# A change to a kernel

A Trainium2 kernel in raw Bass. Each change is traced through the code before it is run; then its result is given, and at the end why.

## The inputs

From the reference program:

~~~python
kernel_name = 'mk_gnn_resnorm_d2_gnn_r64_9df5e3'
~~~

The reference program's inputs, by name, type and shape:

~~~text
x: float32 [100000, 64]
src: int32 [25000]
dst: int32 [25000]
edge_attr_16: float32 [25000, 16]
edge_attr_3: float32 [25000, 3]
L0_gnn_W: float32 [64, 256]
L0_gnn_W_edge: float32 [16, 256]
L0_gnn_att_src: float32 [4, 64]
L0_gnn_att_dst: float32 [4, 64]
L0_gnn_att_edge: float32 [4, 64]
L0_gnn_bias: float32 [256]
L0_gnn_Wp: float32 [256, 64]
L0_gnn_bp: float32 [64]
L0_gnn_gamma: float32 [64]
L0_gnn_beta: float32 [64]
L1_gnn_Wd1: float32 [3, 64]
L1_gnn_bd1: float32 [64]
L1_gnn_g1: float32 [64]
L1_gnn_b1: float32 [64]
L1_gnn_Wd2: float32 [64, 64]
L1_gnn_bd2: float32 [64]
L1_gnn_g2: float32 [64]
L1_gnn_b2: float32 [64]
L1_gnn_W1: float32 [64, 64]
L1_gnn_W2: float32 [64, 64]
L1_gnn_W3: float32 [64, 64]
~~~

## The kernel

This version passes the check below. Parts that the changes do not touch are left out, as marked.

~~~python
import concourse.bass as bass
from concourse import mybir
from contextlib import ExitStack
N, E, F, H = 100000, 25000, 64, 4
EPS = 1e-5
BIG = 1.0e30
SKIP = 8388608.0
EXP_AND_LN = 6
COLS = 512
NODES = 2 * COLS
DENSE = -(-N // NODES)
UNITS = 50
TILES = 4 * UNITS
EP = UNITS * COLS
QR = TILES // 2
PAIRS = UNITS // 2
REAL = -(-E // COLS)
UPPER = REAL // 2
STEPS = REAL - UPPER
# ... lines 20 to 23 left out
AX = mybir.AxisListType
# ... lines 25 to 39 left out
class Unit:
    def __init__(self, i, off):
        self.i, self.off = i, off
    def back(self, n):
        return Unit(self.i, self.off - n)
    def count(self, n=1):
        return self.i * 4 + (self.off + n)
    def halves(self, n=0):
        return self.i * 2 + (self.off // 2 + n)
    def thirds(self, n=0):
        return self.off // 3 + n
    def quarters(self, n=0):
        return self.i + (self.off // 4 + n)
    def edges(self, n=0):
        return EdgePair(self.i, self.off // 4 - n)
    def static(self):
        return isinstance(self.i, int)
    def valid(self, n):
        return not self.static() or 0 <= self.count(0) < n
LEAD = 3
class Period:
    def __init__(self, u):
        self.n = u.off + LEAD
    def new(self):
        return 0 <= self.n < STEPS
    def old(self):
        return 1 <= self.n <= STEPS
    def valid(self):
        return self.new() or self.old()
class EdgePair:
    def __init__(self, i, off):
        self.i, self.off = i, off
# ... lines 72 to 75 left out
def atleast(eng, sem, value):
    if not isinstance(value, int) or value > 0:
        eng.wait_ge(sem, value)
# ... lines 79 to 100 left out
def slots(total, skew, body, ahead=0):
    for k in range(-ahead, total + skew):
        body(Unit(0, k))
def gnn(nc, x, gidx, drow, dblk, eaT, ea3, p64, p128, out):
# ... lines 105 to 111 left out
    with ExitStack() as ctx:
        def sb(name, shape, dt=fp32):
            return ctx.enter_context(nc.sbuf_tensor(name, shape, dt))
        def sem(name):
            return ctx.enter_context(nc.semaphore(name))
        def places(ph, phase):
            def buffer(name, shape, dt=fp32):
                return ph.enter_context(nc.sbuf_tensor(f"{phase}_{name}", shape, dt))
            def semaphore(name):
                return ph.enter_context(nc.semaphore(f"{phase}_{name}"))
            return buffer, semaphore
        twin = [ctx.enter_context(nc.psum_tensor(f"twin{i}", [128, 2 * COLS], fp32)) for i in range(2)]
        bank = [twin[i // 2][:, (i % 2) * COLS:(i % 2 + 1) * COLS] for i in range(4)]
        bank += [ctx.enter_context(nc.psum_tensor(f"bank{i}", [128, COLS], fp32)) for i in range(4, 8)]
# ... lines 126 to 128 left out
        XT = sb("XT", [128, EP])
        def c64(n):
            return prm64[:, P64[n][0]:P64[n][1]]
        def c128(n):
            return prm[:, P128[n][0]:P128[n][1]]
        ident, Cm = c128("ident"), c128("C")
# ... lines 135 to 141 left out
        eps1, eps2 = sb("eps1", [128, 1]), sb("eps2", [128, 1])
# ... lines 143 to 146 left out
        Wd1 = sb("Wd1", [7, 128])
# ... lines 148 to 150 left out
        b2parts = sb("b2parts", [96, 4, 128], bf16)
        ones = sb("ones", [96, 128], bf16)
        Wd2 = sb("Wd2", [128, 128])
# ... lines 154 to 182 left out
                    nc.tensor.matmul(bank[4][:, 0:1], Wp[:, h, :], c64("bias")[:, h:h + 1],
                                     start=(h == 0), stop=(h == H - 1))
# ... lines 185 to 246 left out
        with ExitStack() as ph:
            sbp, semp = places(ph, "dense")
# ... lines 249 to 264 left out
            turned = [sbp(f"turned{i}", [128, COLS]) for i in range(2)]
            eab = sbp("eab", [48, COLS])
            lrow = sbp("lrow", [48, COLS])
            pGC, pT, pP, pX, pA = twin, bank[4], bank[5], bank[6], bank[7]
# ... lines 269 to 291 left out
            def _(sp):
# ... lines 293 to 313 left out
                def slot(u):
# ... lines 315 to 358 left out
            def _(pe):
# ... lines 360 to 403 left out
                def slot(u):
# ... lines 405 to 420 left out
            def _(act):
# ... lines 422 to 472 left out
                def slot(u):
# ... lines 474 to 493 left out
            def _(dve):
# ... lines 495 to 524 left out
                def scale(u):
# ... lines 526 to 547 left out
                def slot(u):
# ... lines 549 to 571 left out
        straddler, straddling = sb("straddler", [128, 1]), sb("straddling", [128, 1])
        with ExitStack() as ph:
            sbp, semp = places(ph, "weigh")
# ... lines 575 to 600 left out
            loaded, ends_made, turned, chained, back, stepped, weights_done, exps_asked, exps_made, saved = (
# ... lines 602 to 650 left out
            def _(dve):
# ... lines 652 to 747 left out
                dve.wait_ge(exps_made, 1)
# ... lines 749 to 755 left out
                step(nc.vector.tensor_tensor(rest[:, :, :, :], weight[:, :, :, :], part[:, 0, :, :, :], ALU.subtract))
# ... lines 757 to 762 stand in the diff
            mask = [sbp(f"mask{i}", [128, COLS], bf16) for i in range(2)]
# ... lines 764 to 792 left out
            def _(sp):
                def load(u):
                    b = u.off % 2
                    atleast(sp, scanned, 2 * u.count(-1))
                    for s in range(2):
                        sp.dma_start(wt[b][12 * s:12 * s + 12, :], weight_rows[:, columns(u, s)]).then_inc(w_loaded[b], 16)
                        sp.dma_start(mask[b][64 * s:64 * s + 64, :],
                                     mask_rows[2:3, columns(u, s)].to_broadcast([64, COLS])).then_inc(w_loaded[b], 16)
# ... lines 801 to 807 left out
                def slot(u):
# ... lines 809 to 811 left out
                        load(u.back(-1))
# ... lines 813 to 818 stand in the diff
            def _(pool):
# ... lines 820 to 834 left out
                def slot(u):
# ... lines 836 to 851 left out
            def _(pe):
# ... lines 853 to 887 left out
                def slot(u):
# ... lines 889 to 913 left out
                    if u.back(2).valid(PAIRS):
# ... lines 915 to 920 stand in the diff
                    atleast(act, rows_made, u.count(-3) * 4)
                    nc.scalar.activation(xd[u.off % 4][0:64, :], XT[64:128, columns(u, 0)], ACT.Identity,
                                         bias=c128("beta")[64:128, :])
                    nc.scalar.activation(xd[u.off % 4][64:128, :], XT[64:128, columns(u, 1)], ACT.Identity,
                                         bias=c128("beta")[64:128, :])
# ... lines 926 to 928 left out
                def elu_parts(u):
# ... lines 930 to 932 left out
                    nc.scalar.activation(ex[:, :], ys[b][:, :], ACT.Exp, scale=-1.0, bias=c0x[:, :])
                    nc.scalar.activation(rl[:, :], ys[b][:, :], ACT.Relu, scale=-1.0, bias=c0x[:, :]).then_inc(e_made, 1)
                def square(u):
# ... lines 936 to 938 left out
                    nc.scalar.activation(hc[:, :], pH[:, :], ACT.Identity, bias=ncbeta[:, :]).then_inc(sq_made, 1)
                def square_y(u):
                    act.wait_ge(yc_made, u.count(1))
                    atleast(act, s_made, u.count(0))
                    nc.scalar.activation(q2[:, :, :], yc[u.off % 2][:, :, :], ACT.Square, scale=F ** -0.5).then_inc(squared, 1)
                def slot(u):
# ... lines 945 to 951 left out
                        square_y(u.back(3))
# ... lines 953 to 958 stand in the diff
                    dve.wait_ge(w_loaded[u.off % 2], u.halves(1) * 64)
# ... lines 960 to 967 left out
                def scan(u, s):
                    b, half = u.off % 2, slice(64 * s, 64 * s + 64)
# ... lines 970 to 1008 left out
                def scale(u):
# ... lines 1010 to 1033 left out
                def slot(u):
# ... lines 1035 to 1067 left out
                        if k == 6 and u.back(1).valid(PAIRS):
                            residual(u.back(1))
# ... lines 1070 to 1075 stand in the diff
            targets = [sbp(f"targets{i}", [128, 4, 2 * F]) for i in range(3)]
            mask = [sbp(f"mask{i}", [128, COLS], bf16) for i in range(3)]
# ... lines 1078 to 1082 left out
            decay = [sbp(f"decay{i}", [128, COLS]) for i in range(2)]
            share = [sbp(f"share{i}", [128, COLS]) for i in range(2)]
# ... lines 1085 to 1102 stand in the diff
            every = sbp("every", [128, 128])
            along, width = sbp("along", [1, 128]), sbp("width", [1, 1])
            place, node = sbp("place", [128, 1]), sbp("node", [128, 1])
# ... lines 1106 to 1108 left out
            t_res = sbp("t_res", [64, 128])
            t_cen, t_sqr, t_row = (sbp(n, [128, F]) for n in ("t_cen", "t_sqr", "t_row"))
# ... lines 1111 to 1159 stand in the diff
                    for s in sides(u.off):
                        e = edge_unit(u, s)
# ... lines 1162 to 1164 left out
                    atleast(sp, fell_made, u.count(-2))
                    for s in sides(u.off):
                        e = edge_unit(u, s)
                        half, at = slice(64 * s, 64 * s + 64), slice(e * COLS, (e + 1) * COLS)
                        sp.dma_start(mask[b][half, :], mask_rows[1:2, at].to_broadcast([64, COLS])).then_inc(mask_in[b], 16)
                        sp.dma_start(goes[b][half, :], mask_rows[0:1, at].to_broadcast([64, COLS])).then_inc(mask_in[b], 16)
                def keep(u):
                    b, at = u.off % 2, slice(u.off * COLS, (u.off + 1) * COLS)
                    sp.wait_ge(topped, u.count(1))
                    sp.dma_start(kept_columns[0][:, at], top[b][64:128, 1:]).then_inc(kept[b], 16)
                    sp.wait_ge(summed, 2 * u.count(1))
                    sp.dma_start(kept_columns[1][:, at], den[b][64:128, :]).then_inc(kept[b], 16)
                    sp.dma_start(kept_columns[2][:, at], num[b][64:128, :]).then_inc(kept[b], 16)
# ... lines 1178 to 1189 stand in the diff
                pool.reg_mov(last_row, N - 1)
# ... lines 1191 to 1208 left out
                def slot(u):
# ... lines 1210 to 1238 left out
            def _(pe):
                def count_tail():
                    pe.wait_ge(cleared, 3)
                    nc.tensor.matmul(pW[:, 0:1], every[:, :], straddling[:, :], start=True, stop=True)
                    nc.tensor.matmul(pW[:, 1:2], along[:, :], width[:, :], start=True, stop=True).then_inc(counted, 1)
                def turn_lead():
                    pe.wait_ge(lead_in, 16)
                    nc.tensor.transpose(pL[:, 0:128], lead[:, :], ident).then_inc(lead_turned, 1)
                def turn(u):
                    b = u.off % 3
                    pe.wait_ge(gathered[b], arrived(u, 64))
                    pe.wait_ge(targets_in[b], arrived(u, 16))
                    atleast(pe, exps_made, u.count(0))
                    for j in range(4):
                        nc.tensor.transpose(pS[:, j * 128:(j + 1) * 128], sources[b][:, j, :], ident)
                    atleast(pe, held, u.count(0))
                    for j in range(4):
                        last = nc.tensor.transpose(pT[:, j * 128:(j + 1) * 128], targets[b][:, j, :], ident)
                    last.then_inc(turned, 1)
                def logits(u):
                    b = u.off % 2
                    pe.wait_ge(copied, u.count(1))
                    pe.wait_ge(held, u.count(1))
                    pe.wait_ge(d_made, u.count(2))
                    atleast(pe, below_made, u.count(0))
                    nc.tensor.matmul(pL[:, :], W2b[:, :], xs[b][:, :], start=True, stop=False)
                    nc.tensor.matmul(pL[:, :], W1b[:, :], xt[b][:, :], start=False, stop=False)
                    return nc.tensor.matmul(pL[:, :], ident, D(u.off), start=False, stop=True)
                def values(u):
                    b = u.off % 2
# ... lines 1269 to 1296 stand in the diff
                    pe.wait_ge(topped, u.count(1))
                    nc.tensor.matmul(pS[:, :], marks[:, :], mask[u.off % 3][:, :], start=True, stop=False)
                    nc.tensor.matmul(pS[:, :], ident, top[b][:, 0:COLS], start=False, stop=False)
                    nc.tensor.matmul(pS[:, :], minus[:, :], top[b][:, 1:], start=False, stop=True).then_inc(fell_made, 1)
                def turn_columns(to, columns):
                    for j in range(4):
                        last = nc.tensor.transpose(to[:, j * 128:(j + 1) * 128], columns[:, j * 128:(j + 1) * 128], ident)
                    return last
                def turn_denominators(u):
                    pe.wait_ge(summed, 2 * u.count(0) + 1)
                    atleast(pe, quo_made, u.count(0))
                    turn_columns(pDen, den[u.off % 2])
                def turn_numerators(u):
                    turn_columns(pW, xt[u.off % 2])
                    pe.wait_ge(summed, 2 * u.count(1))
# ... lines 1312 to 1321 stand in the diff
                        last.then_inc(linear, 1)
# ... lines 1323 to 1341 stand in the diff
            def _(act):
                act.add_instruction(mybir.InstLoadActFuncSet(
                    name=nc.get_next_instruction_name(), engine=mybir.EngineType.Activation, act_func_set_id=EXP_AND_LN))
                def guess_inverse(u):
                    act.wait_ge(rows_made, turn_of(u))
                    atleast(act, quo_made, u.count(0))
                    nc.scalar.activation(ln_den[:, :, :], by_rows(pDen), ACT.Ln).then_inc(inverse_steps, 1)
                    act.wait_ge(inverse_steps, 2 * u.count(0) + 1)
                    nc.scalar.activation(inv[:, :, :], ln_den[:, :, :], ACT.Exp, scale=-1.0).then_inc(inverse_steps, 1)
                def guess_roots(u):
                    act.wait_ge(s2_made, u.count(1))
                    atleast(act, roots_made, u.count(0))
                    nc.scalar.activation(ve[:, :], s2[:, :], ACT.Identity, bias=eps1[:, :]).then_inc(root_steps, 1)
                    act.wait_ge(root_steps, 4 * u.count(0) + 1)
                    nc.scalar.activation(ln[:, :], ve[:, :], ACT.Ln).then_inc(root_steps, 1)
                    act.wait_ge(root_steps, 4 * u.count(0) + 2)
                    nc.scalar.activation(guess[:, :], ln[:, :], ACT.Exp, scale=-0.5).then_inc(root_steps, 1)
                    act.wait_ge(root_steps, 4 * u.count(0) + 3)
                    nc.scalar.activation(halved[:, :], guess[:, :], ACT.Square, scale=0.5 ** 0.5).then_inc(root_steps, 1)
                def copy(u):
                    act.wait_ge(turned, u.count(1))
                    atleast(act, fell_made, u.count(-1))
                    nc.scalar.activation(xs[u.off % 2][:, :], pS[:, :], ACT.Copy).then_inc(copied, 1)
                def exps(u):
                    b = u.off % 2
                    act.wait_ge(below_made, u.count(1))
                    act.wait_ge(fell_made, u.count(1))
                    atleast(act, summed, 2 * u.count(-1))
                    nc.scalar.activation(decay[b][:, :], pS[:, :], ACT.Exp)
                    nc.scalar.activation(share[b][:, :], below[:, :], ACT.Exp).then_inc(exps_made, 1)
                def square(u):
# ... lines 1373 to 1423 stand in the diff
                nc.scalar.activation(t_sqr[:, :], t_cen[:, :], ACT.Square, scale=F ** -0.5).then_inc(tail_exps, 1)
                act.wait_ge(tail_steps, 10)
                nc.scalar.activation(t_ve[:, :], t_s2[:, :], ACT.Identity, bias=eps1[:, :]).then_inc(tail_exps, 1)
                act.wait_ge(tail_exps, 3)
                nc.scalar.activation(t_ln[:, :], t_ve[:, :], ACT.Ln).then_inc(tail_exps, 1)
                act.wait_ge(tail_exps, 4)
                nc.scalar.activation(t_guess[:, :], t_ln[:, :], ACT.Exp, scale=-0.5).then_inc(tail_exps, 1)
                act.wait_ge(tail_exps, 5)
                nc.scalar.activation(t_halved[:, :], t_guess[:, :], ACT.Square, scale=0.5 ** 0.5).then_inc(tail_exps, 1)
            @block.vector
            def _(dve):
                def prepare():
                    nc.vector.memset(lead[:, :], 0.0).then_inc(cleared, 1)
                    nc.vector.memset(every[:, :], 1.0)
                    nc.vector.memset(width[:, :], float(STEPS * COLS))
                    nc.vector.memset(marks[:, :], 0.0)
                    for t in (W2b, W1b, W3b):
                        nc.vector.memset(t[:, :], 0.0)
                    nc.vector.memset(xt[1][:, COLS - 1:COLS], 0.0)
                    nc.vector.memset(top[1][:, COLS:COLS + 1], -BIG)
                    nc.vector.memset(den[1][:, COLS - 1:COLS], 0.0)
                    nc.vector.memset(num[1][:, COLS - 1:COLS], 0.0).then_inc(cleared, 1)
                    dve.wait_ge(cleared, 2)
                    nc.vector.tensor_tensor_scan(along[:, :], every[0:1, :], every[0:1, :], 0.0, ALU.mult, ALU.add)
                    for s in range(2):
                        half = slice(64 * s, 64 * s + 64)
                        nc.vector.memset(marks[64 * s:64 * s + 1, half], 1.0)
                        nc.vector.tensor_copy(W2b[half, half], c128("Wqq")[0:64, 0:64])
                        nc.vector.tensor_copy(W1b[half, half], c128("Wqq")[64:128, 0:64])
                        last = nc.vector.tensor_copy(W3b[half, half], c128("Wv")[0:64, 64:128])
                    last.then_inc(cleared, 1)
                def number_tail():
# ... lines 1456 to 1473 stand in the diff
                    dve.wait_ge(mask_in[u.off % 3], arrived(u, 32))
                    if u.back(2).valid(STEPS):
                        dve.wait_ge(rows_made, turn_of(u.back(2)))
                    atleast(dve, held, u.count(0))
                    nc.vector.tensor_tensor_scan(xt[b][:, :], goes[u.off % 3][:, :], pT[:, :],
                                                 xt[1 - b][:, COLS - 1:COLS], ALU.mult, ALU.add).then_inc(held, 1)
                def maxima(u):
                    b = u.off % 2
                    before = top[1 - b][:, COLS:COLS + 1]
                    dve.wait_ge(linear, turn_of(u))
                    dve.wait_ge(mask_in[u.off % 3], arrived(u, 32))
                    atleast(dve, topped, u.count(0))
                    atleast(dve, fell_made, u.count(-1))
                    atleast(dve, kept[b], 48 * u.halves(0))
                    nc.vector.tensor_copy(top[b][:, 0:1], before).then_inc(carried, 1)
                    nc.vector.tensor_tensor_scan(top[b][:, 1:], mask[u.off % 3][:, :], pL[:, :], before, ALU.add, ALU.max)\
                        .then_inc(topped, 1)
                def subtract_top(u):
                    b = u.off % 2
                    dve.wait_ge(topped, u.count(1))
                    atleast(dve, exps_made, u.count(0))
                    nc.vector.tensor_tensor(below[:, :], pL[:, :], top[b][:, 1:], ALU.subtract).then_inc(below_made, 1)
                def weigh(u):
                    b = u.off % 2
                    dve.wait_ge(exps_made, u.count(1))
                    dve.wait_ge(fell_made, u.count(1))
                    nc.vector.tensor_tensor(term[b][:, :], share[b][:, :], pW[:, :], ALU.mult).then_inc(term_made, 1)
                def scan_denominators(u):
                    b = u.off % 2
                    dve.wait_ge(exps_made, u.count(1))
                    atleast(dve, summed, 2 * u.count(0))
                    if u.back(2).valid(STEPS):
                        dve.wait_ge(rows_made, turn_of(u.back(2)))
                    atleast(dve, kept[b], 48 * u.halves(0))
                    nc.vector.tensor_tensor_scan(den[b][:, :], decay[b][:, :], share[b][:, :],
                                                 den[1 - b][:, COLS - 1:COLS], ALU.mult, ALU.add).then_inc(summed, 1)
                def scan_numerators(u):
                    b = u.off % 2
                    dve.wait_ge(term_made, u.count(1))
                    nc.vector.tensor_tensor_scan(num[b][:, :], decay[b][:, :], term[b][:, :],
                                                 num[1 - b][:, COLS - 1:COLS], ALU.mult, ALU.add).then_inc(summed, 1)
                def divide(u):
                    dve.wait_ge(inverse_steps, 2 * u.count(1))
                    dve.wait_ge(rows_made, turn_of(u))
                    atleast(dve, over_made, u.count(0))
                    nc.vector.tensor_tensor(off[:, :, :], by_rows(pDen), inv[:, :, :], ALU.mult).then_inc(off_made, 1)
                    nc.vector.tensor_tensor(quo[:, :, :], by_rows(pNum), inv[:, :, :], ALU.mult).then_inc(quo_made, 1)
                def refine_quotient(u):
                    dve.wait_ge(off_made, u.count(1))
                    dve.wait_ge(quo_made, u.count(1))
                    atleast(dve, res_made, u.count(0))
                    nc.vector.scalar_tensor_tensor(over[:, :, :], off[:, :, :], 2.0, quo[:, :, :], ALU.subtract, ALU.mult)\
                        .then_inc(over_made, 1)
                def residual(u):
                    dve.wait_ge(over_made, u.count(1))
                    atleast(dve, cen_made, u.count(0))
                    nc.vector.tensor_tensor(res[:, :, :], by_rows(pW), over[:, :, :], ALU.subtract).then_inc(res_made, 1)
                def average(u):
                    dve.wait_ge(res_made, u.count(1))
                    atleast(dve, cen_made, u.count(0))
                    nc.vector.tensor_reduce(total[:, :], res[:, :, :], AX.X, ALU.add).then_inc(total_made, 1)
# ... lines 1535 to 1540 left out
                def sum_squares(u):
                    dve.wait_ge(sqr_made, u.count(1))
                    atleast(dve, root_steps, 4 * u.count(0))
                    nc.vector.tensor_reduce(s2[:, :], sqr[:, :, :], AX.X, ALU.add).then_inc(s2_made, 1)
# ... lines 1545 to 1551 left out
                def scale(u):
                    dve.wait_ge(roots_made, u.count(1))
                    atleast(dve, scattered[u.off % 4], u.quarters(0) * 128)
# ... lines 1555 to 1591 stand in the diff
                        divide(a)
                        refine_quotient(a)
                        residual(a)
                    if u.valid(STEPS):
# ... lines 1596 to 1602 stand in the diff
                    if u.valid(STEPS):
# ... lines 1604 to 1617 stand in the diff
                b = (UPPER - 1) % 2
# ... lines 1619 to 1629 left out
                step(7, nc.vector.scalar_tensor_tensor(t_res[:, :], t_quo[:, 0:1].to_broadcast([64, 128]), t_both[:, 1:2],
# ... lines 1631 to 1642 left out
def _layout(a):
# ... lines 1644 to 1656 left out
    before, after = np.concatenate([edge, d[:-1]]), np.concatenate([d[1:], edge])
# ... lines 1658 to 1661 left out
    ea3 = e3.reshape(3, PAIRS, 2, COLS).transpose(2, 0, 1, 3).reshape(6, PAIRS * COLS)
    ea3 = np.concatenate([ea3, np.ones((1, PAIRS * COLS), np.float32)], axis=0)
# ... lines 1664 to 1712 left out
~~~

## The check

Each version is built for the chip and then run in the instruction-level simulator with its race detector on. The run must end, and the outputs must be finite and agree with the reference within bounds. A version can fail by a data race, a semaphore race, a deadlock, NaN or inf, wrong values, a read of memory that it has not written, or a refusal by the build. The simulator fills memory that was never written with NaN and refuses most reads of bytes that still belong to an earlier tile. The race detector takes semaphore waits and drains, with what follows from them, as order. Queue order serves between TensorE's matmuls and transposes, except in the row-tile case below; on another engine it does not order a compute instruction's write after an earlier compute instruction's read, whatever the distance. It also counts as data races, when nothing orders them, two engines on one PSUM bank and 32-partition quadrant, reads included; two matmuls from different row tiles of one tiling mode into one bank and quadrant; and two Pool instructions in which different Q7 cores both read or both write the same 16 partitions, the cores being counted from each operand's start partition. A wait on an engine's compute instruction covers its earlier compute instructions. Most reads of SBUF or PSUM bytes last written under another tensor's name are refused, padding included.

## Change 1, to the kernel above

~~~diff
--- before.py
+++ after.py
@@ -757,6 +757,106 @@
                 step(nc.vector.tensor_copy(part[:, 1, :, :, :], rest[:, :, :, :]))
                 step(nc.vector.tensor_tensor(weight[:, :, :, :], rest[:, :, :, :], part[:, 1, :, :, :], ALU.subtract))
                 nc.vector.tensor_copy(part[:, 2, :, :, :], weight[:, :, :, :]).then_inc(weights_done, 1)
+        def strip(n):
+            return XT[:, EP - (n + 1) * COLS:EP - n * COLS].rearrange("p (r f) -> p r f", f=F)
+        def D(n):
+            return XT[:, EP - (n % 4 + 1) * COLS:EP - (n % 4) * COLS]
+        def by_rows(t):
+            return t[:, :].rearrange("p (r f) -> p r f", f=F)
+        def sides(n):
+            return (0, 1) if n < UPPER else (1,)
+        ea = [sb(f"ea{i}", [7, COLS]) for i in range(2)]
+        d_sq, nrm = [strip(11), strip(12)], [strip(13), strip(14)]
+        d1 = XT[:, EP - 16 * COLS:EP - 15 * COLS]
+        d_s2, d_ve, d_ln, d_guess, d_halved, d_off, d_w = (sb(n, [128, 16]) for n in (
+            "d_s2", "d_ve", "d_ln", "d_guess", "d_halved", "d_off", "d_w"))
+        pX = [bank[3], bank[4]]
+        ea_in = [sem(f"ea_in{i}") for i in range(2)]
+        linear, rows_made, d_squared, d_summed, d_root_steps, d_off_made, d_roots_made, d_normed, d_made = (
+            sem(n) for n in ("linear", "turns_made", "d_squared", "d_summed", "d_root_steps", "d_off_made", "d_roots_made",
+                             "d_normed", "d_made"))
+        FORE = [Period(Unit(0, k)) for k in range(-LEAD, 0)]
+        def load_distances(sp, p):
+            atleast(sp, linear, p.n - 1)
+            for s in sides(p.n):
+                e = UPPER * s + p.n
+                sp.dma_start(ea[p.n % 2][3 * s:3 * s + 3, :],
+                             ea3[3 * (e % 2):3 * (e % 2) + 3, (e // 2) * COLS:(e // 2 + 1) * COLS])\
+                    .then_inc(ea_in[p.n % 2], 16)
+            if p.n < 2:
+                sp.dma_start(ea[p.n][6:7, :], ea3[6:7, 0:COLS]).then_inc(ea_in[p.n], 16)
+        def distances(pe, p):
+            atleast(pe, d_made, p.n)
+            if p.new():
+                pe.wait_ge(ea_in[p.n % 2], 16 * (2 * (p.n // 2) + 1 + len(sides(p.n))))
+                for j in range(4):
+                    c = slice(j * 128, (j + 1) * 128)
+                    last = nc.tensor.matmul(pX[0][:, c], ea[p.n % 2][:, c], Wd1[:, :], start=True, stop=True)
+            if p.old():
+                nc.tensor.matmul(pX[1][:, :], ones[:, :], b2parts[:, :, :].rearrange("k j m -> k (j m)"),
+                                 start=True, stop=False)
+                for j in range(4):
+                    c = slice(j * 128, (j + 1) * 128)
+                    last = nc.tensor.matmul(pX[1][:, c], d1[:, c], Wd2[:, :], start=False, stop=(j == 3))
+            return last
+        def turn_distances(pe, p):
+            pe.wait_ge(d_normed, p.n + 1)
+            for k in range(2):
+                for j in range(4):
+                    if (p.new(), p.old())[k]:
+                        last = nc.tensor.transpose(pX[k][:, j * 128:(j + 1) * 128],
+                                                   nrm[k][:, 2 * j:2 * j + 2, :].rearrange("p r f -> p (r f)"), ident)
+            return last
+        def square_distances(act, p):
+            act.wait_ge(linear, p.n + 1)
+            atleast(act, d_summed, p.n)
+            for k in range(2):
+                if (p.new(), p.old())[k]:
+                    last = nc.scalar.activation(d_sq[k][:, :, :], by_rows(pX[k]), ACT.Square, scale=F ** -0.5)
+            last.then_inc(d_squared, 1)
+        def guess_distance_roots(act, p):
+            act.wait_ge(d_summed, p.n + 1)
+            atleast(act, d_roots_made, p.n)
+            nc.scalar.activation(d_ve[:, :], d_s2[:, :], ACT.Identity, bias=eps1[:, :]).then_inc(d_root_steps, 1)
+            act.wait_ge(d_root_steps, 4 * p.n + 1)
+            nc.scalar.activation(d_ln[:, :], d_ve[:, :], ACT.Ln).then_inc(d_root_steps, 1)
+            act.wait_ge(d_root_steps, 4 * p.n + 2)
+            nc.scalar.activation(d_guess[:, :], d_ln[:, :], ACT.Exp, scale=-0.5).then_inc(d_root_steps, 1)
+            act.wait_ge(d_root_steps, 4 * p.n + 3)
+            nc.scalar.activation(d_halved[:, :], d_guess[:, :], ACT.Square, scale=0.5 ** 0.5).then_inc(d_root_steps, 1)
+        def gelus(act, p):
+            act.wait_ge(rows_made, p.n + 1)
+            if p.new():
+                last = nc.scalar.activation(d1[:, :], pX[0][:, :], ACT.Gelu, bias=c128("b1"), scale=c128("g1"))
+            if p.old():
+                last = nc.scalar.activation(D(p.n - 1), pX[1][:, :], ACT.Gelu, bias=c128("b2"), scale=c128("g2"))
+            last.then_inc(d_made, 1)
+            act.add_instruction(mybir.InstLoadActFuncSet(
+                name=nc.get_next_instruction_name(), engine=mybir.EngineType.Activation, act_func_set_id=EXP_AND_LN))
+        def sum_distances(dve, p):
+            dve.wait_ge(d_squared, p.n + 1)
+            atleast(dve, d_root_steps, 4 * p.n)
+            if p.n == 0:
+                nc.vector.memset(d_s2[:, 8:16], 1.0)
+            for k in range(2):
+                if (p.new(), p.old())[k]:
+                    last = nc.vector.tensor_reduce(d_s2[:, 8 * k:8 * k + 8], d_sq[k][:, :, :], AX.X, ALU.add)
+            last.then_inc(d_summed, 1)
+        def norm_distances(dve, p):
+            dve.wait_ge(d_root_steps, 4 * (p.n + 1))
+            nc.vector.scalar_tensor_tensor(d_off[:, :], d_ve[:, :], -1.0, d_halved[:, :], ALU.mult, ALU.mult)\
+                .then_inc(d_off_made, 1)
+            dve.wait_ge(d_off_made, p.n + 1)
+            nc.vector.scalar_tensor_tensor(d_w[:, :], d_off[:, :], 1.5, d_guess[:, :], ALU.add, ALU.mult)\
+                .then_inc(d_roots_made, 1)
+            dve.wait_ge(d_roots_made, p.n + 1)
+            atleast(dve, rows_made, p.n)
+            for k in range(2):
+                if (p.new(), p.old())[k]:
+                    last = nc.vector.tensor_tensor(
+                        nrm[k][:, :, :], by_rows(pX[k]),
+                        d_w[:, 8 * k:8 * k + 8].unsqueeze(2).to_broadcast([128, 8, F]), ALU.mult)
+            last.then_inc(d_normed, 1)
         with ExitStack() as ph:
             sbp, semp = places(ph, "first")
             wt = [sbp(f"wt{i}", [24, COLS], bf16) for i in range(2)]
@@ -813,6 +913,8 @@
                     if u.back(4).valid(PAIRS):
                         store(u.back(4))
                 slots(PAIRS, 5, slot)
+                for p in FORE:
+                    load_distances(sp, p)
                 for b in range(2):
                     sp.wait_ge(stored[b], 32 * ((PAIRS + 1 - b) // 2))
             @block.gpsimd
@@ -915,6 +1017,9 @@
                         to_rows(u.back(2), 2)
                         to_rows(u.back(2), 3)
                 slots(PAIRS, 5, slot)
+                for p in FORE:
+                    distances(pe, p).then_inc(linear, 1)
+                    turn_distances(pe, p).then_inc(rows_made, 1)
             @block.scalar
             def _(act):
                 def copy_targets(u):
@@ -953,6 +1058,10 @@
                     if u.back(1).valid(PAIRS):
                         elu_parts(u.back(1))
                 slots(PAIRS, 5, slot)
+                for p in FORE:
+                    square_distances(act, p)
+                    guess_distance_roots(act, p)
+                    gelus(act, p)
             @block.vector
             def _(dve):
                 def own_part(u):
@@ -1070,6 +1179,9 @@
                     if u.back(3).valid(PAIRS):
                         flag(u.back(3))
                 slots(PAIRS, 5, slot)
+                for p in FORE:
+                    sum_distances(dve, p)
+                    norm_distances(dve, p)
         with ExitStack() as ph:
             sbp, semp = places(ph, "second")
             sources = [sbp(f"sources{i}", [128, 4, 2 * F]) for i in range(3)]
@@ -1085,18 +1197,11 @@
             term = [sbp(f"term{i}", [128, COLS]) for i in range(2)]
             den = [sbp(f"den{i}", [128, COLS]) for i in range(2)]
             num = [sbp(f"num{i}", [128, COLS]) for i in range(2)]
-            def strip(n):
-                return XT[:, n * COLS:(n + 1) * COLS].rearrange("p (r f) -> p r f", f=F)
             ln_den, inv, quo, off, over, res, sqr = (strip(n) for n in range(4, 11))
             cen = [sbp(f"cen{i}", [128, 8, F]) for i in range(2)]
             orow = [sbp(f"orow{i}", [128, 8, F]) for i in range(4)]
             total, s2 = sbp("total", [128, 8]), sbp("s2", [128, 8])
             ve, ln, guess, halved, gap, w = (sbp(n, [128, 8]) for n in ("ve", "ln", "guess", "halved", "gap", "w"))
-            ea = [sbp(f"ea{i}", [7, COLS]) for i in range(2)]
-            d_sq, nrm = [strip(11), strip(12)], [strip(13), strip(14)]
-            d1 = XT[:, 15 * COLS:16 * COLS]
-            d_s2, d_ve, d_ln, d_guess, d_halved, d_off, d_w = (sbp(n, [128, 16]) for n in (
-                "d_s2", "d_ve", "d_ln", "d_guess", "d_halved", "d_off", "d_w"))
             W2b, W1b, W3b = (sbp(n, [128, 128]) for n in ("W2b", "W1b", "W3b"))
             marks = sbp("marks", [128, 128], bf16)
             lead = sbp("lead", [128, 128])
@@ -1111,49 +1216,30 @@
             t_total, t_s2, t_ve, t_ln, t_guess, t_halved, t_gap, t_w = (sbp(n, [128, 1]) for n in (
                 "t_total", "t_s2", "t_ve", "t_ln", "t_guess", "t_halved", "t_gap", "t_w"))
             pS, pT, pL, pW, pDen, pNum = bank[0], bank[1], bank[2], bank[5], bank[6], bank[7]
-            pX = [bank[3], bank[4]]
             gathered = [semp(f"gathered{i}") for i in range(3)]
             scattered = [semp(f"scattered{i}") for i in range(4)]
             mask_in = [semp(f"mask_in{i}") for i in range(3)]
             targets_in = [semp(f"targets_in{i}") for i in range(3)]
-            ea_in = [semp(f"ea_in{i}") for i in range(2)]
             kept = [semp(f"kept{i}") for i in range(2)]
-            (turned, copied, held, linear, topped, carried, fell_made, below_made, exps_made, term_made, summed,
-             rows_made, inverse_steps, off_made, quo_made, over_made, res_made, total_made, cen_made, sqr_made,
+            (turned, copied, held, topped, carried, fell_made, below_made, exps_made, term_made, summed,
+             inverse_steps, off_made, quo_made, over_made, res_made, total_made, cen_made, sqr_made,
              s2_made, root_steps, gap_made, roots_made, out_made, cleared) = (
                  semp(n) for n in (
-                     "turned", "copied", "held", "linear", "topped", "carried", "fell_made", "below_made", "exps_made",
-                     "term_made", "summed", "rows_made", "inverse_steps", "off_made", "quo_made", "over_made",
+                     "turned", "copied", "held", "topped", "carried", "fell_made", "below_made", "exps_made",
+                     "term_made", "summed", "inverse_steps", "off_made", "quo_made", "over_made",
                      "res_made", "total_made", "cen_made", "sqr_made", "s2_made", "root_steps", "gap_made",
                      "roots_made", "out_made", "cleared"))
-            d_squared, d_summed, d_root_steps, d_off_made, d_roots_made, d_normed, d_made = (semp(n) for n in (
-                "d_squared", "d_summed", "d_root_steps", "d_off_made", "d_roots_made", "d_normed", "d_made"))
             lead_in, lead_turned, counted, tail_in, tail_steps, tail_exps, tail_turned, tail_out = (semp(n) for n in (
                 "lead_in", "lead_turned", "counted", "tail_in", "tail_steps", "tail_exps", "tail_turned", "tail_out"))
             block = ph.enter_context(nc.Block())
             def edge_unit(u, s):
                 return UPPER * s + u.off
-            def sides(n):
-                return (0, 1) if n < UPPER else (1,)
             def arrived(u, each):
                 return each * (2 * u.thirds(1) - (2 - len(sides(u.off))))
             def turn_of(u):
                 return u.off + LEAD + 1
-            def D(n):
-                return XT[:, (n % 4) * COLS:(n % 4 + 1) * COLS]
-            def by_rows(t):
-                return t[:, :].rearrange("p (r f) -> p r f", f=F)
             @block.sync
             def _(sp):
-                def load_distances(p):
-                    atleast(sp, linear, p.n - 1)
-                    for s in sides(p.n):
-                        e = UPPER * s + p.n
-                        sp.dma_start(ea[p.n % 2][3 * s:3 * s + 3, :],
-                                     ea3[3 * (e % 2):3 * (e % 2) + 3, (e // 2) * COLS:(e // 2 + 1) * COLS])\
-                            .then_inc(ea_in[p.n % 2], 16)
-                    if p.n < 2:
-                        sp.dma_start(ea[p.n][6:7, :], ea3[6:7, 0:COLS]).then_inc(ea_in[p.n], 16)
                 def load(u):
                     b = u.off % 3
                     atleast(sp, turned, u.count(-2))
@@ -1178,12 +1264,12 @@
                 def slot(u):
                     p = Period(u)
                     if p.new():
-                        load_distances(p)
+                        load_distances(sp, p)
                     if u.valid(STEPS):
                         load(u)
                     if u.back(3).valid(STEPS):
                         keep(u.back(3))
-                slots(STEPS, 3, slot, LEAD)
+                slots(STEPS, 3, slot)
             @block.gpsimd
             def _(pool):
                 last_row = pool.alloc_register("last_out_row")
@@ -1269,28 +1355,6 @@
                     atleast(pe, res_made, u.count(0))
                     nc.tensor.matmul(pW[:, :], W3b[:, :], xs[b][:, :], start=True, stop=False)
                     nc.tensor.matmul(pW[:, :], ident, D(u.off), start=False, stop=True)
-                def distances(p):
-                    atleast(pe, d_made, p.n)
-                    if p.new():
-                        pe.wait_ge(ea_in[p.n % 2], 16 * (2 * (p.n // 2) + 1 + len(sides(p.n))))
-                        for j in range(4):
-                            c = slice(j * 128, (j + 1) * 128)
-                            last = nc.tensor.matmul(pX[0][:, c], ea[p.n % 2][:, c], Wd1[:, :], start=True, stop=True)
-                    if p.old():
-                        nc.tensor.matmul(pX[1][:, :], ones[:, :], b2parts[:, :, :].rearrange("k j m -> k (j m)"),
-                                         start=True, stop=False)
-                        for j in range(4):
-                            c = slice(j * 128, (j + 1) * 128)
-                            last = nc.tensor.matmul(pX[1][:, c], d1[:, c], Wd2[:, :], start=False, stop=(j == 3))
-                    return last
-                def turn_distances(p):
-                    pe.wait_ge(d_normed, p.n + 1)
-                    for k in range(2):
-                        for j in range(4):
-                            if (p.new(), p.old())[k]:
-                                last = nc.tensor.transpose(pX[k][:, j * 128:(j + 1) * 128],
-                                                           nrm[k][:, 2 * j:2 * j + 2, :].rearrange("p r f -> p (r f)"), ident)
-                    return last
                 def falls(u):
                     b = u.off % 2
                     pe.wait_ge(carried, u.count(1))
@@ -1312,10 +1376,8 @@
                     return turn_columns(pNum, num[u.off % 2])
                 def slot(u):
                     p = Period(u)
-                    if u.off == -LEAD:
-                        count_tail()
                     if p.valid():
-                        last = distances(p)
+                        last = distances(pe, p)
                     if u.valid(STEPS):
                         last = logits(u)
                     if u.off < STEPS:
@@ -1323,19 +1385,20 @@
                     if u.valid(STEPS):
                         values(u)
                         falls(u)
-                    if u.off == -1:
-                        turn_lead()
                     if u.back(-1).valid(STEPS):
                         turn(u.back(-1))
                     if u.valid(STEPS):
                         turn_denominators(u)
                     if p.valid():
-                        last = turn_distances(p)
+                        last = turn_distances(pe, p)
                     if u.valid(STEPS):
                         last = turn_numerators(u)
                     if u.off < STEPS:
                         last.then_inc(rows_made, 1)
-                slots(STEPS, 0, slot, LEAD)
+                count_tail()
+                turn_lead()
+                turn(Unit(0, 0))
+                slots(STEPS, 0, slot)
                 pe.wait_ge(tail_steps, 7)
                 nc.tensor.matmul(pL[:, 0:F], t_res[:, :], ident[0:64, 0:F], start=True, stop=True).then_inc(tail_turned, 1)
             @block.scalar
@@ -1373,51 +1436,26 @@
                     act.wait_ge(cen_made, u.count(1))
                     atleast(act, s2_made, u.count(0))
                     nc.scalar.activation(sqr[:, :, :], cen[u.off % 2][:, :, :], ACT.Square, scale=F ** -0.5).then_inc(sqr_made, 1)
-                def square_distances(p):
-                    act.wait_ge(linear, p.n + 1)
-                    atleast(act, d_summed, p.n)
-                    for k in range(2):
-                        if (p.new(), p.old())[k]:
-                            last = nc.scalar.activation(d_sq[k][:, :, :], by_rows(pX[k]), ACT.Square, scale=F ** -0.5)
-                    last.then_inc(d_squared, 1)
-                def guess_distance_roots(p):
-                    act.wait_ge(d_summed, p.n + 1)
-                    atleast(act, d_roots_made, p.n)
-                    nc.scalar.activation(d_ve[:, :], d_s2[:, :], ACT.Identity, bias=eps1[:, :]).then_inc(d_root_steps, 1)
-                    act.wait_ge(d_root_steps, 4 * p.n + 1)
-                    nc.scalar.activation(d_ln[:, :], d_ve[:, :], ACT.Ln).then_inc(d_root_steps, 1)
-                    act.wait_ge(d_root_steps, 4 * p.n + 2)
-                    nc.scalar.activation(d_guess[:, :], d_ln[:, :], ACT.Exp, scale=-0.5).then_inc(d_root_steps, 1)
-                    act.wait_ge(d_root_steps, 4 * p.n + 3)
-                    nc.scalar.activation(d_halved[:, :], d_guess[:, :], ACT.Square, scale=0.5 ** 0.5).then_inc(d_root_steps, 1)
-                def gelus(p):
-                    act.wait_ge(rows_made, p.n + 1)
-                    if p.new():
-                        last = nc.scalar.activation(d1[:, :], pX[0][:, :], ACT.Gelu, bias=c128("b1"), scale=c128("g1"))
-                    if p.old():
-                        last = nc.scalar.activation(D(p.n - 1), pX[1][:, :], ACT.Gelu, bias=c128("b2"), scale=c128("g2"))
-                    last.then_inc(d_made, 1)
-                    act.add_instruction(mybir.InstLoadActFuncSet(
-                        name=nc.get_next_instruction_name(), engine=mybir.EngineType.Activation, act_func_set_id=EXP_AND_LN))
                 def slot(u):
                     a, p = u.back(1), Period(u)
                     if a.valid(STEPS):
                         guess_inverse(a)
                     if p.valid():
-                        square_distances(p)
+                        square_distances(act, p)
                     if u.valid(STEPS):
                         exps(u)
                     if a.valid(STEPS):
                         square(a)
                     if p.valid():
-                        guess_distance_roots(p)
+                        guess_distance_roots(act, p)
                     if a.valid(STEPS):
                         guess_roots(a)
                     if u.back(-1).valid(STEPS):
                         copy(u.back(-1))
                     if p.valid():
-                        gelus(p)
-                slots(STEPS, 1, slot, LEAD)
+                        gelus(act, p)
+                copy(Unit(0, 0))
+                slots(STEPS, 1, slot)
                 act.wait_ge(tail_steps, 3)
                 nc.scalar.activation(t_exp[:, :], t_fall[:, :], ACT.Exp).then_inc(tail_exps, 1)
                 act.wait_ge(tail_steps, 9)
@@ -1456,18 +1494,21 @@
                     dve.wait_ge(counted, 1)
                     nc.vector.tensor_scalar(node[:, :], pW[:, 0:1], 0.0, SKIP, ALU.is_equal, ALU.mult).then_inc(cleared, 1)
                     nc.vector.tensor_scalar(place[:, :], pW[:, 1:2], float(-STEPS * COLS - 1), None, ALU.add).then_inc(cleared, 1)
-                    dve.wait_ge(cleared, 5)
-                    nc.vector.tensor_tensor(node[:, :], node[:, :], straddler[:, :], ALU.max)
+                    nc.vector.tensor_scalar(w[:, 0:1], pW[:, 1:2], float(STEPS * COLS), SKIP, ALU.is_gt, ALU.mult).then_inc(cleared, 1)
+                    dve.wait_ge(cleared, 6)
+                    nc.vector.tensor_tensor(node[:, :], node[:, :], straddler[:, :], ALU.max).then_inc(cleared, 1)
+                    dve.wait_ge(cleared, 7)
+                    nc.vector.tensor_tensor(node[:, :], node[:, :], w[:, 0:1], ALU.max)
                     nc.vector.tensor_tensor(place[:, :], place[:, :], pW[:, 0:1], ALU.add).then_inc(cleared, 1)
-                    dve.wait_ge(cleared, 6)
+                    dve.wait_ge(cleared, 8)
                     nc.vector.tensor_scalar(place[:, :], place[:, :], 0.0, None, ALU.max).then_inc(cleared, 1)
                     nc.vector.tensor_copy(node_i[:, :], node[:, :])
-                    dve.wait_ge(cleared, 7)
+                    dve.wait_ge(cleared, 9)
                     nc.vector.tensor_copy(place_i[:, :], place[:, :]).then_inc(cleared, 1)
                 def start_targets():
                     dve.wait_ge(lead_turned, 1)
                     nc.vector.tensor_copy(xt[1][:, COLS - 1:COLS], pL[:, 0:1]).then_inc(cleared, 1)
-                    dve.wait_ge(cleared, 9)
+                    dve.wait_ge(cleared, 11)
                 def hold(u):
                     b = u.off % 2
                     dve.wait_ge(turned, u.count(1))
@@ -1555,37 +1596,8 @@
                     nc.vector.scalar_tensor_tensor(orow[u.off % 4][:, :, :], cen[u.off % 2][:, :, :], -1.0,
                                                    w[:, :].unsqueeze(2).to_broadcast([128, 8, F]), ALU.mult, ALU.mult)\
                         .then_inc(out_made, 1)
-                def sum_distances(p):
-                    dve.wait_ge(d_squared, p.n + 1)
-                    atleast(dve, d_root_steps, 4 * p.n)
-                    if p.n == 0:
-                        nc.vector.memset(d_s2[:, 8:16], 1.0)
-                    for k in range(2):
-                        if (p.new(), p.old())[k]:
-                            last = nc.vector.tensor_reduce(d_s2[:, 8 * k:8 * k + 8], d_sq[k][:, :, :], AX.X, ALU.add)
-                    last.then_inc(d_summed, 1)
-                def norm_distances(p):
-                    dve.wait_ge(d_root_steps, 4 * (p.n + 1))
-                    nc.vector.scalar_tensor_tensor(d_off[:, :], d_ve[:, :], -1.0, d_halved[:, :], ALU.mult, ALU.mult)\
-                        .then_inc(d_off_made, 1)
-                    dve.wait_ge(d_off_made, p.n + 1)
-                    nc.vector.scalar_tensor_tensor(d_w[:, :], d_off[:, :], 1.5, d_guess[:, :], ALU.add, ALU.mult)\
-                        .then_inc(d_roots_made, 1)
-                    dve.wait_ge(d_roots_made, p.n + 1)
-                    atleast(dve, rows_made, p.n)
-                    for k in range(2):
-                        if (p.new(), p.old())[k]:
-                            last = nc.vector.tensor_tensor(
-                                nrm[k][:, :, :], by_rows(pX[k]),
-                                d_w[:, 8 * k:8 * k + 8].unsqueeze(2).to_broadcast([128, 8, F]), ALU.mult)
-                    last.then_inc(d_normed, 1)
                 def slot(u):
                     a, p = u.back(1), Period(u)
-                    if u.off == -LEAD:
-                        prepare()
-                    if u.off == 0:
-                        number_tail()
-                        start_targets()
                     if u.valid(STEPS):
                         hold(u)
                     if a.valid(STEPS):
@@ -1596,7 +1608,7 @@
                         maxima(u)
                         subtract_top(u)
                     if p.valid():
-                        sum_distances(p)
+                        sum_distances(dve, p)
                     if a.valid(STEPS):
                         average(a)
                         centre(a)
@@ -1604,14 +1616,17 @@
                         weigh(u)
                         scan_denominators(u)
                     if p.valid():
-                        norm_distances(p)
+                        norm_distances(dve, p)
                     if u.valid(STEPS):
                         scan_numerators(u)
                     if a.valid(STEPS):
                         sum_squares(a)
                         refine_roots(a)
                         scale(a)
-                slots(STEPS, 1, slot, LEAD)
+                prepare()
+                number_tail()
+                start_targets()
+                slots(STEPS, 1, slot)
                 def step(n, ins):
                     ins.then_inc(tail_steps, 1)
                     dve.wait_ge(tail_steps, n)
~~~

### Trace

1. The hunks in order.
 - New shared block before phase "first": `strip`, `D`, `by_rows`, `sides`; `ea` and the `d_*` tiles through `sb`; strips and `D` now counted from the end of `XT`; `pX = [bank[3], bank[4]]`; semaphores `ea_in`, `linear`, `rows_made` (string "turns_made") and the `d_*` ones through `sem`; `FORE`; the distance helpers, which now take the engine.
 - SP, PE, ACT and DVE of phase "first": a loop over `FORE` after `slots(PAIRS, 5, slot)`.
 - Phase "second": the old tiles, semaphores and helpers removed; `linear` and `rows_made` leave its tuple.
 - SP, PE, ACT and DVE slots of "second": start at 0 instead of -3, with `count_tail`, `turn_lead`, `turn(Unit(0, 0))`, `copy(Unit(0, 0))`, `prepare`, `number_tail` and `start_targets` called before them.
 - `number_tail`: one more test into `w[:, 0:1]`, and `cleared` counts 6 to 11.

2. Constants. N = 100000, E = 25000: `REAL` = 49, `UPPER` = 24, `STEPS` = 25, `PAIRS` = 25, `EP` = 25600. `FORE` holds off = -3, -2, -1, so p.n = 0, 1, 2. p.n = 0 is new only; 1 and 2 are both new and old.

3. Strips. `strip(11)` is `XT` columns 19456 to 19968, `d1` is 17408 to 17920, `D(0)` is 25088 to 25600, `D(1)` is 24576 to 25088. `D` uses positions 0 to 3 from the end, the strips 4 to 14, `d1` position 15: no overlap. Can a FORE write meet a late read of `XT`? ACT reads it in `copy_targets`. ACT's first FORE write, to `d_sq`, follows `act.wait_ge(linear, p.n + 1)`, and PE raises `linear` only behind its whole slot loop. The PE waits on those copies lie in lines left out, so this place stays open without a finding.

4. Inputs for p.n = 0. SP: `sides(0)` gives two loads of 16 and the row of ones 16, so `ea_in[0]` = 48. PE waits for 16 * (0 + 1 + 2) = 48. For p.n = 1, `ea_in[1]` = 48 and the wait is 48. For p.n = 2, `atleast(sp, linear, 1)` protects `ea[0]`; two more loads give 80 and the wait is 16 * (2 + 1 + 2) = 80. These agree, provided `linear` is fresh.

5. Names. All phases are bodies inside the single function `gnn`, and helpers read `rows_made` when called. What does `rows_made` mean within phase "first"? Its `copy_targets` holds `atleast(act, rows_made, u.count(-3) * 4)`. That variable counts four per unit and protects `xd`. For u.off = 24 it waits for (24 - 3) * 4 = 84. The new block also binds `rows_made`, before that phase, in the same function.

6. Two cases cover the left-out binding. If phase "first" binds `rows_made` among its own semaphores, that binding replaces the new one before FORE is traced; `gelus` and `norm_distances` read the replaced variable, and PE's `.then_inc(rows_made, 1)` raises it. If phase "first" does not bind it, its slot code uses the new "turns_made" semaphore. In both cases slot code and FORE share one semaphore, because ACT's wait and PE's FORE increment resolve to one variable of `gnn`. The string "turns_made" changes the label, not the Python name.

7. Value when ACT reaches FORE. The `copy_targets` wait alone, at the last unit, shows at least 84. Four `to_rows` calls per unit over 25 units point to 100. `gelus` then has `act.wait_ge(rows_made, p.n + 1)`, that is 1, 2 and 3. All are already met.

8. First FORE trip, p.n = 0.
 - PE writes `pX[0]` (bank 3) by four matmuls and raises `linear`.
 - ACT squares it; DVE reduces it and raises `d_summed`.
 - ACT runs the four root steps; `d_root_steps` reaches 4.
 - DVE waits for 4, makes `d_off` and `d_w`, then reads `by_rows(pX[0])` into `nrm[0]` and raises `d_normed`.
 - PE waits `d_normed` 1 and writes four transposes into bank 3.
 - ACT, right after issuing the last root step, meets wait 1 and issues the Gelu reading `pX[0][:, :]`.
 Does another wait order the Gelu behind the transposes? Between them ACT has only the root-step waits, all before `norm_distances`. None names `d_normed` or a PE event of this period. The Gelu read of bank 3 is therefore unordered with DVE's read in `norm_distances` and with PE's transposes. The Trainium skill's page on PSUM says two engines on one bank and quadrant at once collide, reads included. A data race on every schedule.

9. Does something stop the run earlier? DVE's `atleast(dve, rows_made, p.n)` is also met too early, which only loosens it. The remaining FORE waits have their increments, among them `d_squared` 1, `d_summed` 1, `d_root_steps` 4, `d_off_made` 1, `d_roots_made` 1, `d_normed` 1. No cycle forms. The FORE increments of the shared semaphore come from PE, behind its slot work, so they do not unsettle the `xd` waits. If another part of phase "first" binds `linear` or `pX`, those lines are left out.

10. Phase "second". `rows_made` is no longer bound there. `guess_inverse(0)` waits `turn_of(0)` = 4 on a semaphore carried over with a large count, unless it is cleared or reissued. If it was entered through `semp` of "first", it has also been returned and may share a number with a new one. That is a second fault, later in time; the builder's treatment of a returned semaphore is not shown.

11. `cleared`. `prepare` gives 3; `number_tail` gives 4, 5, 6, waits 6; node max 7, wait 7; place add 8, wait 8; place max 9, wait 9; `place_i` 10; `start_targets` 11, wait 11. DVE agrees with itself. Formerly `place_i` was ready at 8. Pool's waits on `cleared` stand in lines left out and are not in the diff, so whether they ask for too little cannot be read.

12. Moved preambles. PE: `count_tail` waits `cleared` 3, raised by `prepare`; DVE then waits `counted`; `turn_lead` raises `lead_turned`, for which `start_targets` waits; `turn(0)` raises `turned` for ACT's `copy(0)` and DVE's `hold(0)`. No cycle. The slots at off = 0 start with p.n = 3, and `d_made` 3 comes from FORE.

13. Weighing. The certain fault met first is the shared `rows_made`: the Gelu of p.n = 0 is unordered with DVE's read and PE's transposes in bank 3. The carried semaphore in "second" follows later and could show as a semaphore race or a builder objection, less likely to be first. The forecast is a data race.

Verdict before the run: it fails with a data race (chance of passing: 6 in 100).

### Result

The version failed with a data race.

~~~text
PsumBankConflict: PSUM bank conflict (core 0): DVE READ(twin1) and the earlier Activation READ(twin1) both use PSUM bank 3, partitions 0-31, and nothing orders them: the earlier instruction is Activation instruction #1298 and engine DVE is only synchronized with Activation instructions through #1297.
Prior Instruction I-12915 : ACT Activation wait:S[first_rows_made]>=1 out=[dt.float32@XT_set+17408:[[25600, 128], [1, 512]]] in=[dt.float32@twin1_set+512:[[1024, 128], [1, 512]], dt.float32@prm_set+4:[[1425, 128], [1, 1]], dt.float32@prm_set+3:[[1425, 128], [1, 1]], 0] func=ActivationFunctionType.Gelu  update:S[d_made]++1
Current Instruction I-14881 : DVE TensorTensor wait:S[d_roots_made]>=1 out=[dt.float32@XT_set+18432:[[25600, 128], [1, 512]]] in=[dt.float32@twin1_set+512:[[1024, 128], [1, 512]], dt.float32@d_w_set:[[16, 128], [1, 8], [0, 64]]] op=AluOpType.mult  update:S[d_normed]++1
~~~

## Trying a fix

Steps 5 to 8 found it: `first_rows_made` is the rebound variable, so Activation #1298, the Gelu, reads bank 3 unordered with DVE's `nrm` product, which covers Activation through #1297. The shared count needs its own name; phase "second" must take it back as `rows_made`, curing step 10.

~~~diff
--- before.py
+++ after.py
@@ -773,5 +773,5 @@
         pX = [bank[3], bank[4]]
         ea_in = [sem(f"ea_in{i}") for i in range(2)]
-        linear, rows_made, d_squared, d_summed, d_root_steps, d_off_made, d_roots_made, d_normed, d_made = (
+        linear, turns_made, d_squared, d_summed, d_root_steps, d_off_made, d_roots_made, d_normed, d_made = (
             sem(n) for n in ("linear", "turns_made", "d_squared", "d_summed", "d_root_steps", "d_off_made", "d_roots_made",
                              "d_normed", "d_made"))
@@ -826,5 +826,5 @@
             nc.scalar.activation(d_halved[:, :], d_guess[:, :], ACT.Square, scale=0.5 ** 0.5).then_inc(d_root_steps, 1)
         def gelus(act, p):
-            act.wait_ge(rows_made, p.n + 1)
+            act.wait_ge(turns_made, p.n + 1)
             if p.new():
                 last = nc.scalar.activation(d1[:, :], pX[0][:, :], ACT.Gelu, bias=c128("b1"), scale=c128("g1"))
@@ -851,5 +851,5 @@
                 .then_inc(d_roots_made, 1)
             dve.wait_ge(d_roots_made, p.n + 1)
-            atleast(dve, rows_made, p.n)
+            atleast(dve, turns_made, p.n)
             for k in range(2):
                 if (p.new(), p.old())[k]:
@@ -1020,5 +1020,5 @@
                 for p in FORE:
                     distances(pe, p).then_inc(linear, 1)
-                    turn_distances(pe, p).then_inc(rows_made, 1)
+                    turn_distances(pe, p).then_inc(turns_made, 1)
             @block.scalar
             def _(act):
@@ -1222,4 +1222,5 @@
             targets_in = [semp(f"targets_in{i}") for i in range(3)]
             kept = [semp(f"kept{i}") for i in range(2)]
+            rows_made = turns_made
             (turned, copied, held, topped, carried, fell_made, below_made, exps_made, term_made, summed,
              inverse_steps, off_made, quo_made, over_made, res_made, total_made, cen_made, sqr_made,
~~~

The Gelu of period 0 now waits for PE's transposes, which wait for `d_normed` 1, so bank 3 is ordered. Three FORE increments leave the count at 3, and slot 0 of "second" then reaches `turn_of` = 4. What remains is a second fault hidden so far: Pool's left-out waits on `cleared`, whose counts have moved by two, or another shared name rebound in phase "first". A pass is likelier than not. Chance of passing: 70 in 100.

The patched version passed the check.

The run confirms that `turns_made` orders the Gelu of each FORE period behind PE's transposes; the patched version was not run on a chip. The patch cures the fault, adds no order beyond the intended chain and gives up no part of the change. No run tested the line `rows_made = turns_made` alone, so its cure of step 10 is not proven separately. The forecast's two doubts, about Pool's left-out waits and about another name rebound in phase "first", did not come true under this check.

## Why change 1 failed

The deciding rule comes from the check above and the Trainium skill's PSUM page: two engines must not use one bank and quadrant unordered, reads included. Before the change, `semp` bound `rows_made` in "second", where the helpers ran, so no other counter stood behind the name. A run on a chip could give wrong values: that page measured colliding ScalarE and VectorE reads returning wrong data, and the Gelu can also read values not yet normed.

The trace in hindsight. The forecast was right, and by the real cause. Steps 5 to 8 decided it; the semaphore's printed name confirms the first case of step 6.

Step 8 is false in "Between them ACT has only the root-step waits": `guess_distance_roots` also has `act.wait_ge(d_summed, p.n + 1)`, which likewise comes before `norm_distances`, so the finding stands.

Step 7's 100 rests on left-out `to_rows` lines; 84 follows from the printed wait in `copy_targets`. Step 4 rests on `linear` being fresh. The patched version keeps that name and passes, so no fault from it shows under this check.

Step 10's second fault was hidden behind the first and never shown by a run. In the patched version "second" takes the shared counter back, which holds 3 after FORE, and slot 0 raises it to the awaited 4. The patch touches neither Pool's waits on `cleared` nor the accesses to `XT`, so the pass shows no fault at the places left open in steps 11 and 3.

To carry over. When helpers and semaphores move to an outer scope of one Python function, check whether a phase between the definition and the call binds the same name again, and what value that semaphore already holds at the first helper wait.
